# A change to a kernel

A Trainium2 kernel in Tile for eight cores. Each change is traced through the code before it is run; then its result is given, and at the end why.

## The inputs

From the reference program:

~~~python
kernel_name = 'mk_decoder_postln_d1_seqx_r4_0e3bf9'
~~~

The reference program's inputs, by name, type and shape, before any split over the cores:

~~~text
x: bfloat16 [8, 112, 512]
ctx_512: bfloat16 [8, 375, 128]
L0_attn_wq_down: bfloat16 [384, 512]
L0_attn_wq_up: bfloat16 [2048, 384]
L0_attn_wq_rope: bfloat16 [1024, 384]
L0_attn_q_norm_w: bfloat16 [384]
L0_attn_wkv_down: bfloat16 [128, 512]
L0_attn_kv_norm_w: bfloat16 [128]
L0_attn_wkv_up: bfloat16 [4096, 128]
L0_attn_wk_rope: bfloat16 [64, 512]
L0_attn_wo: bfloat16 [512, 2048]
L0_xattn_Wq: bfloat16 [512, 512]
L0_xattn_Wkv_expand: bfloat16 [1024, 128]
L0_xattn_Wout: bfloat16 [512, 512]
L0_ffn_gate_w: bfloat16 [512, 16]
L0_ffn_gate_b: bfloat16 [16]
L0_ffn_ew1: bfloat16 [16, 512, 128]
L0_ffn_eb1: bfloat16 [16, 128]
L0_ffn_ew2: bfloat16 [16, 128, 512]
L0_ffn_eb2: bfloat16 [16, 512]
L0_ffn_sw1: bfloat16 [2, 512, 2048]
L0_ffn_sb1: bfloat16 [2, 2048]
L0_ffn_sw2: bfloat16 [2, 2048, 512]
L0_ffn_sb2: bfloat16 [2, 512]
~~~

## The kernel

This version passes the check below.

~~~python
import contextlib
import math
import numpy as np
import concourse.bass as bass
import concourse.tile as tile
from concourse import mybir
from concourse.masks import make_causal_mask, make_identity
from concourse.libnrt import PhysicalAddress, get_dma_mask_from_physical, logical_to_physical_core_id
BF = mybir.dt.bfloat16
F16 = mybir.dt.float16
F32 = mybir.dt.float32
ACT = mybir.ActivationFunctionType
ALU = mybir.AluOpType
AX = mybir.AxisListType
POOL = mybir.EngineType.Pool
T = 112
D = 512
ALL = ("core_a", "core_b", "hbm")
QUAD = ("core_b", "hbm")
NEG = -1.0e30
ARMS = 512
MANUAL = {mybir.EngineType.SP, mybir.EngineType.Activation, mybir.EngineType.DVE, mybir.EngineType.PE}
def input_shard_spec():
    return {
        "x": (ALL, None, None),
        "ctx_512": (ALL, None, None),
        "L0_attn_wq_up": (QUAD, None),
        "L0_attn_wq_rope": (QUAD, None),
        "L0_attn_wkv_up": (QUAD, None),
        "L0_attn_wo": (None, QUAD),
        "L0_xattn_Wq": (QUAD, None),
        "L0_xattn_Wkv_expand": (QUAD, None),
        "L0_xattn_Wout": (None, QUAD),
        "L0_ffn_sw1": ("hbm", None, None),
        "L0_ffn_sw2": ("hbm", None, None),
        "L0_ffn_ew1": ("hbm", None, None),
        "L0_ffn_ew2": ("hbm", None, None),
        "L0_ffn_sb1": ("hbm", None),
        "L0_ffn_eb1": ("hbm", None),
    }
def _consts():
    inv = 1.0 / 10000.0 ** (np.arange(0, 64, 2, dtype=np.float64) / 64)
    fr = np.outer(np.arange(T), inv)
    rope = np.zeros((128, 2 * T + 96), np.float32)
    ct, sn = np.cos(fr).T, np.sin(fr).T
    for h in range(2):
        for two in range(2):
            rows = slice(64 * two + 32 * h, 64 * two + 32 * h + 32)
            rope[rows, 0:T] = ct
            rope[rows, T : 2 * T] = -sn if two else sn
    rope[:T, 2 * T : 2 * T + 32] = np.cos(fr)
    rope[:T, 2 * T + 32 : 2 * T + 64] = -np.sin(fr)
    rope[:T, 2 * T + 64 : 2 * T + 96] = np.sin(fr)
    return rope
def _peers(arm):
    base = arm.logical - arm.logical % 8
    out = []
    for r in range(8):
        pa = PhysicalAddress.from_phys(logical_to_physical_core_id(base + r, arm.node_id_4, trn_type="TRN2"))
        out.append((pa, get_dma_mask_from_physical(arm.pa.phys, pa.phys)))
    return out
def kernel(tc, ins, outs):
    nc = tc.nc
    out = outs[0]
    I = {k.replace("L0_", ""): v for k, v in ins.items()}
    V, S, P, G = nc.vector, nc.scalar, nc.tensor, nc.gpsimd
    rdram = nc.inline_tensor(_consts(), name="krope")
    with contextlib.ExitStack() as st:
        pool = st.enter_context(tc.tile_pool(name="sb", bufs=1))
        wk = st.enter_context(tc.tile_pool(name="wk", bufs=2))
        dpool = st.enter_context(tc.tile_pool(name="dr", bufs=1, space=bass.MemoryType.DRAM))
        pmm = st.enter_context(tc.tile_pool(name="pmm", bufs=3, space=bass.MemoryType.PSUM))
        ptp = st.enter_context(tc.tile_pool(name="ptp", bufs=2, space=bass.MemoryType.PSUM))
        pac = st.enter_context(tc.tile_pool(name="pac", bufs=1, space=bass.MemoryType.PSUM))
        def sb(shape, name, dt=BF):
            return pool.tile(shape, dt, name=name)
        def mm_t():
            return pmm.tile([128, 512], F32, name="mmp", tag="mm")
        def tp_t(dt=BF):
            return ptp.tile([128, 512 if dt == F32 else 1024], dt, name="tpp", tag="tp")
        def tm_t():
            return pmm.tile([128, 1024], BF, name="mmb", tag="mm")
        def acc_t(tag):
            return pac.tile([128, 512], F32, name="acc" + tag, tag="acc" + tag)
        def wide_t(tag):
            return pac.tile([128, 1024], BF, name="wide" + tag, tag="acc" + tag)
        def rows_t():
            return [acc_t("0a"), acc_t("0b")]
        def halves(out, lhsT, rhs, start=False, stop=False):
            for h in range(2):
                P.matmul(out[h][0:T, 0:256], lhsT, rhs[:, 256 * h : 256 * h + 256], start=start, stop=stop)
        S.preload_act_table_set("natural_log_exp_and_others")
        every = [sb([T, n, D], f"every{n}{i}") for i, n in enumerate((2, 2, 4))]
        rows_of = [every[(0, 1, 2, 2)[r // 2]][:, r if r < 2 else r - 2 if r < 4 else r - 4, :] for r in range(8)]
        st.enter_context(tc.manual_schedule(engines=MANUAL))
        ident = sb([128, 128], "ident")
        mask = sb([T, T], "mask")
        rope = sb([128, 2 * T + 96], "rope", F32)
        xs = sb([T, D], "xs")
        wqd = sb([128, 3, 512], "wqd")
        wkd = sb([128, 2, 512], "wkd")
        nwb = sb([T, 512], "nwb")
        nwr = sb([1, 512], "nwr")
        ctx = sb([T, 128], "ctx")
        gw = sb([128, 4, 16], "gw")
        gb = sb([T, 16], "gb")
        bia = sb([24, 128], "bia")
        b2 = sb([18, 512], "b2")
        sw1 = [sb([128, 4, 1024], f"sw1_{q}") for q in range(2)]
        sw2 = [sb([128, 8, 512], f"sw2_{q}") for q in range(2)]
        ew1 = sb([128, 8, 512], "ew1")
        ew2 = sb([128, 8, 512], "ew2")
        wqr = sb([128, 2, 384], "wqr")
        wos = sb([128, 4, 512], "wos")
        xwq = sb([128, 4, 128], "xwq")
        xwo = sb([128, 4, 128], "xwo")
        xwkv = sb([128, 2, 128], "xwkv")
        mineC = sb([128, 1280], "mineC", F16)
        scr = sb([1, 2], "scr", F16)
        wkvu = sw2[0][:].rearrange("p a b -> p (a b)")[:, 0:1024].rearrange("p (k c) -> p k c", k=8)
        wqu = sw2[1][:].rearrange("p a b -> p (a b)")[:, 0:1536].rearrange("p (k c) -> p k c", k=4)
        def load_ffn():
            nc.sync.dma_start(scr[:], agC[0:1, 0, 0:2])
            for q in range(2):
                for a in range(2):
                    src = I["ffn_sw1"][0, 256 * a : 256 * a + 256, q * 1024 : (q + 1) * 1024]
                    nc.sync.dma_start(sw1[q][:, 2 * a : 2 * a + 2, :], src.rearrange("(p two) h -> p two h", two=2))
            for q in range(2):
                src = I["ffn_sw2"][0, q * 1024 : (q + 1) * 1024, :].rearrange("(j p) d -> p j d", p=128)
                nc.sync.dma_start(sw2[q][:], src)
            nc.sync.dma_start(
                ew1[:].rearrange("p e (a r) -> p (e a) r", a=2), I["ffn_ew1"].rearrange("e (a p two) h -> p (e a) (two h)", a=2, two=2)
            )
            nc.sync.dma_start(ew2[:], I["ffn_ew2"].rearrange("e p d -> p e d"))
        nc.sync.dma_start(xs[:], I["x"][0, :, :])
        nc.sync.dma_start(wqd[:, 0, :], I["attn_wq_down"][0:128, :])
        nc.sync.dma_start(wqd[:, 1, :], I["attn_wq_down"][128:256, :])
        nc.sync.dma_start(wqd[:, 2, :], I["attn_wq_down"][256:384, :])
        nc.sync.dma_start(wkd[:, 0, :], I["attn_wkv_down"][:, :])
        nc.sync.dma_start(wkd[0:64, 1, :], I["attn_wk_rope"][:, :])
        nc.sync.dma_start(wkvu, I["attn_wkv_up"].rearrange("(h p) c -> p h c", p=128))
        nc.sync.dma_start(wqr[:], I["attn_wq_rope"].rearrange("(c p) f -> p c f", p=128))
        nc.sync.dma_start(wqu, I["attn_wq_up"].rearrange("(h p) c -> p h c", p=128))
        nc.sync.dma_start(rope[0:T, 2 * T :], rdram[0:T, 2 * T :])
        nc.sync.dma_start(rope[:, 0 : 2 * T], rdram[:, 0 : 2 * T])
        nc.sync.dma_start(wos[:], I["attn_wo"].rearrange("(j p) c -> p j c", p=128))
        def load_small():
            nc.sync.dma_start(xwq[:], I["xattn_Wq"].rearrange("p (k c) -> p k c", k=4))
            nc.sync.dma_start(xwkv[:], I["xattn_Wkv_expand"].rearrange("(k p) c -> p k c", p=128))
            nc.sync.dma_start(xwo[:], I["xattn_Wout"].rearrange("(k p) c -> p k c", p=128))
            nc.sync.dma_start(ctx[:], I["ctx_512"][0, 0:T, :])
            nc.sync.dma_start(bia[0:16, :], I["ffn_sb1"].rearrange("s (j p) -> (s j) p", p=128))
            nc.sync.dma_start(bia[16:24, :], I["ffn_eb1"][:, :])
            nc.sync.dma_start(
                gw[:].rearrange("p (a two) e -> p a (two e)", a=2), I["ffn_gate_w"].rearrange("(a p two) e -> p a (two e)", a=2, two=2)
            )
            nc.sync.dma_start(gb[:], I["ffn_gate_b"].rearrange("(o e) -> o e", o=1).broadcast_to([T, 16]))
            nc.sync.dma_start(b2[0:16, :], I["ffn_eb2"][:, :])
            nc.sync.dma_start(b2[16:18, :], I["ffn_sb2"][:, :])
        cosT = rope[:, 0:T]
        sinT = rope[:, T : 2 * T]
        cosN = rope[0:T, 2 * T : 2 * T + 32]
        sinN = rope[0:T, 2 * T + 32 : 2 * T + 96]
        warm = wk.tile([128, 512], BF, name="warm", bufs=1)
        V.memset(warm[:], 0.0)
        make_identity(nc, ident[:])
        nc.gpsimd.dma_start(nwr[:, 0:384], I["attn_q_norm_w"].rearrange("(o e) -> o e", o=1))
        nc.gpsimd.dma_start(nwr[:, 384:512], I["attn_kv_norm_w"].rearrange("(o e) -> o e", o=1))
        make_causal_mask(nc, mask[:], NEG)
        tp = tp_t(F32)
        def busy(out, n):
            for _ in range(n):
                P.matmul(out[:, 0:512], warm[:, 0:128], warm[:], start=True, stop=True)
        busy(tp, 4)
        def const(name, val):
            t = sb([128, 1], name, F32)
            V.memset(t[:], val)
            return t
        ones = sb([1, T], "ones")
        V.memset(ones[:], 1.0)
        eps6 = const("eps6", 1e-6)
        eps5 = const("eps5", 1e-5)
        euler = const("euler", math.e)
        lsc = const("lsc", -0.5 * math.log(192.0))
        krr = sb([T, 4, 2, 2, 32], "krr", F16)
        V.memset(krr[:], 0.0)
        v33 = sb([T, 16, 33], "v33", F16)
        V.memset(v33[:, :, 32:33], 1.0)
        comb = sb([T, 18], "comb")
        V.memset(comb[:], 1.0)
        id16 = sb([128, 128], "id16", F16)
        V.tensor_copy(id16[:], ident[:])
        a1 = [sb([128, 2, 3, 128], f"a1_{i}", F16) for i in range(4)]
        a2 = [sb([128, 2048], f"a2_{i}", F16) for i in range(4)]
        bo = [sb([128, 2048], f"bo_{i}", F16) for i in range(4)]
        agC = sb([128, 4, 1280], "agC", F16)
        x3 = sb([T, D], "x3")
        x2m = sb([128, 4, T], "x2m", F16)
        cx = dpool.tile([8, 2, T], BF, name="cx")
        ypm = sb([128, 4, T], "ypm", F16)
        a1f = [t[:].rearrange("p c ch f -> p (c ch f)") for t in a1]
        def rope_w(s):
            return a1[s][:]
        def abs_w(s):
            return a2[s][:]
        def out_w(s):
            return bo[s][:]
        with tc.collective(
            replica_groups=[list(range(8))],
            shared_outs=[t[:] for t in (*a1[1:], *a2[1:], *bo[1:], agC, x2m, cx, ypm, *every)],
            sems=19,
        ) as cc:
            def piece(arm, src, dst, flip, k):
                pa = _peers(arm)[arm.logical % 8 ^ flip][0]
                return ([src], [bass.Dst(dst, rid=pa.rid, pnc=pa.pnc, write_sem=cc.sems[k].sem)])
            def send(*pieces):
                cc.remote_dma_fused(
                    [bass.RemoteDMATransfer(dma_engine_mask=0xFFFF, pieces=list(pieces), alu_op=bass.HOSTGEN_ALU_COPY)]
                )
            def fan_out(arm, src, dsts, k):
                send(piece(arm, src, dsts[2], 2, k), piece(arm, src, dsts[1], 1, k + 1))
            def forward(arm, src, dst, wait, k, landed, n=16):
                cc.wait_inc(cc.sems[wait], n, acquire=[landed], block_collective=True)
                send(piece(arm, src, dst, 1, k))
            def exchange_queries():
                a2f = [t[:] for t in a2]
                for arm in tc.SwitchCoreId([POOL], n=ARMS):
                    send(piece(arm, a1f[0], a1f[2], 2, 0))
                    send(piece(arm, a1f[0], a1f[1], 1, 1))
                    send(piece(arm, a2f[0][:, 0:1024], a2f[2][:, 0:1024], 2, 3))
                    send(piece(arm, a2f[0], a2f[1], 1, 4))
                    send(piece(arm, a2f[0][:, 1024:2048], a2f[2][:, 1024:2048], 2, 3))
                    forward(arm, a1f[2], a1f[3], 0, 2, a1[2][:])
                    forward(arm, a2f[2], a2f[3], 3, 5, a2f[2], 32)
                for i, buf in enumerate((a1, a2)):
                    cc.wait_inc(cc.sems[3 * i + 1], 16, acquire=[buf[1][:]])
                    cc.wait_inc(cc.sems[3 * i + 2], 16, acquire=[buf[3][:]])
            def exchange_outputs():
                bof = [t[:] for t in bo]
                for arm in tc.SwitchCoreId([POOL], n=ARMS):
                    me = arm.logical % 8
                    fan_out(arm, bof[0], bof, 6)
                    mine, over = agC[:, me % 4, :], agC[:, (me ^ 2) % 4, :]
                    send(piece(arm, mineC[:], mine, 2, 9), piece(arm, mineC[:], mine, 1, 10), piece(arm, mineC[:], mine, 0, 10))
                    forward(arm, bof[2], bof[3], 6, 8, bof[2])
                    forward(arm, over, over, 9, 11, agC[:])
                cc.wait_inc(cc.sems[7], 16, acquire=[bo[1][:]])
                cc.wait_inc(cc.sems[8], 16, acquire=[bo[3][:]])
                cc.wait_inc(cc.sems[10], 32, acquire=[agC[:]])
                cc.wait_inc(cc.sems[11], 16, acquire=[agC[:]])
            tp = tp_t()
            for k in range(4):
                P.transpose(tp[:, k * T : (k + 1) * T], xs[:, k * 128 : (k + 1) * 128], ident[0:T, 0:T])
            xT = sb([128, 4, T], "xT")
            V.tensor_copy(xT[:].rearrange("p k t -> p (k t)"), tp[:, 0 : 4 * T])
            wdT = sb([128, 4, 576], "wdT")
            ps = acc_t("0a")
            ps2 = acc_t("1")
            ps3 = acc_t("0b")
            wtp = {}
            def down_t(j):
                tp = wtp[j] = tm_t() if j < 3 else tp_t()
                n = 64 if j == 4 else 128
                for k in range(4):
                    src = wqd[:, j, k * 128 : (k + 1) * 128] if j < 3 else wkd[0:n, j - 3, k * 128 : (k + 1) * 128]
                    P.transpose(tp[:, k * 128 : k * 128 + n], src, ident[0:n, 0:n])
                tv = tp[:, 0:512].rearrange("p (k n) -> p k n", k=4)
                if j == 4:
                    V.tensor_copy(
                        wdT[:, :, 512:576].rearrange("p k (two i) -> p k two i", two=2),
                        tv[:, :, 0:64].rearrange("p k (i two) -> p k two i", two=2),
                    )
                else:
                    (S.copy if j in (0, 3) else V.tensor_copy)(wdT[:, :, j * 128 : j * 128 + n], tv[:, :, 0:n])
            def down(j):
                o = ps[0:T, j * 128 : (j + 1) * 128] if j < 3 else ps2[0:T, 0:128] if j == 3 else ps3[0:T, 0:64]
                n = 64 if j == 4 else 128
                for k in range(4):
                    P.matmul(o, xT[:, k, :], wdT[:, k, j * 128 : j * 128 + n], start=(k == 0), stop=(k == 3))
            down_t(0)
            down_t(1)
            down_t(2)
            down_t(3)
            down(0)
            down(1)
            down(2)
            down(3)
            down_t(4)
            nps = tp_t(F32)
            P.matmul(nps[0:T, :], ones[:], nwr[:], start=True, stop=True)
            V.tensor_copy(nwb[:], nps[0:T, :])
            down(4)
            def absorb_mm(ch):
                pa = mm_t() if ch < 3 else tm_t()
                for hh in range(4):
                    o = pa[:, hh * 128 : hh * 128 + 128]
                    if ch < 3:
                        P.matmul(o, wqu[:, hh, ch * 128 : (ch + 1) * 128], wkvu[:, 2 * hh, :], start=True, stop=True)
                    else:
                        P.transpose(o, wkvu[:, 2 * hh + 1, :], ident[:])
                return pa
            def absorb_cp(ch, pa, copy):
                copy(a2[0][:, ch * 512 : (ch + 1) * 512], pa[:, 0:512])
            junk = sb([T, 512], "junk")
            ss = sb([T, 2], "ss", F32)
            S.activation(junk[:, 0:384], ps[0:T, 0:384], ACT.Square, scale=1.0 / math.sqrt(384.0), accum_out=ss[:, 0:1])
            kv = ps2[0:T, 0:128]
            S.activation(junk[:, 384:512], kv, ACT.Square, scale=1.0 / math.sqrt(128.0), accum_out=ss[:, 1:2])
            absorb_cp(3, absorb_mm(3), V.tensor_copy)
            tpr = tm_t()
            for i in range(6):
                P.transpose(tpr[:, i * 128 : (i + 1) * 128], wqr[:, i // 3, (i % 3) * 128 : (i % 3 + 1) * 128], ident[:])
            tv = tpr[:, 0:768].rearrange("p (i f two) -> p i two f", i=6, two=2)
            av = a1[0][:].rearrange("p c ch f -> p (c ch) f")
            pa0 = absorb_mm(0)
            lg = sb([T, 2], "lg", F32)
            S.activation(lg[:], ss[:], ACT.Ln, bias=eps6[0:T, :])
            rst = sb([T, 2], "rst", F32)
            S.activation(rst[:, 0:1], lg[:, 0:1], ACT.Exp, scale=-0.5, bias=lsc[0:T, :])
            S.activation(rst[:, 1:2], lg[:, 1:2], ACT.Exp, scale=-0.5)
            S.copy(av.rearrange("p i (two f) -> p i two f", two=2), tv)
            absorb_cp(0, pa0, S.copy)
            qn = sb([T, 384], "qn", F16)
            kvn = sb([T, 128], "kvn", F16)
            V.scalar_tensor_tensor(qn[:], ps[0:T, 0:384], rst[:, 0:1], nwb[:, 0:384], ALU.mult, ALU.mult)
            V.scalar_tensor_tensor(kvn[:], kv, rst[:, 1:2], nwb[:, 384:512], ALU.mult, ALU.mult)
            k1 = sb([T, 2, 32], "k1", F32)
            k2 = sb([T, 2, 32], "k2", F32)
            V.tensor_mul(k1[:], ps3[0:T, 0:64].rearrange("p (two i) -> p two i", two=2), cosN.unsqueeze(1).broadcast_to([T, 2, 32]))
            V.tensor_mul(k2[:, 0, :], ps3[0:T, 32:64], sinN[:, 0:32])
            V.tensor_mul(k2[:, 1, :], ps3[0:T, 0:32], sinN[:, 32:64])
            qcT = sb([128, 3, T], "qcT", F16)
            kvcT = sb([128, T], "kvcT", F16)
            kpad = sb([128, 4, T], "kpad", F16)
            tp = tp_t(F16)
            for j in range(3):
                P.transpose(tp[:, j * T : (j + 1) * T], qn[:, j * 128 : (j + 1) * 128], id16[0:T, 0:T])
            P.transpose(tp[:, 3 * T : 4 * T], kvn[:], id16[0:T, 0:T])
            absorb_cp(1, absorb_mm(1), S.copy)
            absorb_cp(2, absorb_mm(2), S.copy)
            nc.sync.dma_start(scr[:], a2[0][0:1, 1534:1536])
            load_small()
            V.tensor_copy(qcT[:].rearrange("p k t -> p (k t)"), tp[:, 0 : 3 * T])
            V.tensor_copy(kvcT[:], tp[:, 3 * T : 4 * T])
            V.tensor_add(k1[:], k1[:], k2[:])
            for h in range(2):
                V.tensor_copy(krr[:, h, :, h, :], k1[:])
            for h in range(2):
                V.tensor_sub(krr[:, 2 + h, :, h, :], k1[:], krr[:, h, :, h, :])
            maskb = mask[:].unsqueeze(1).broadcast_to([T, 4, T])
            qaT = sb([128, 16, T], "qaT", F16)
            qhi = sb([128, 8, T], "qhi", F16)
            qlo = sb([128, 8, T], "qlo", F16)
            vv = sb([T, 16, 128], "vv", F16)
            tiles = {}
            y = []
            def f2(ap):
                return ap.rearrange("p a b -> p (a b)")
            def vproj(g):
                ps = mm_t()
                P.matmul(ps[0:T, :], kvcT[:], abs_w(g)[:, 1536:2048], start=True, stop=True)
                (V.tensor_copy if g == 3 else S.copy)(f2(vv[:, 4 * g : 4 * g + 4, :]), ps[0:T, :])
            def q_rope_mm(g):
                ps = mm_t()
                for c in range(2):
                    for ch in range(3):
                        P.matmul(ps[:, c * T : (c + 1) * T], rope_w(g)[:, c, ch, :], qcT[:, ch, :], start=(ch == 0), stop=(ch == 2))
                tiles["qr", g] = ps
            def q_rope(g):
                ps = tiles["qr", g]
                t1 = wk.tile([128, 2, T], F32, name="t1")
                t2 = wk.tile([128, 2, T], F32, name="t2")
                V.tensor_mul(t1[:], ps[:, 0 : 2 * T].rearrange("p (c t) -> p c t", c=2), cosT.unsqueeze(1).broadcast_to([128, 2, T]))
                for a, b in ((0, 64), (64, 0)):
                    V.tensor_mul(
                        t2[a : a + 64],
                        ps[b : b + 64, 0 : 2 * T].rearrange("p (c t) -> p c t", c=2),
                        sinT[b : b + 64, :].unsqueeze(1).broadcast_to([64, 2, T]),
                    )
                V.tensor_add(f2(qhi[:, 2 * g : 2 * g + 2, :]), f2(t1[:]), f2(t2[:]))
                tiles["t", g] = t1, t2
            def q_low(g):
                t1, t2 = tiles["t", g]
                V.tensor_sub(f2(t1[:]), f2(t1[:]), f2(qhi[:, 2 * g : 2 * g + 2, :]))
                V.tensor_add(f2(qlo[:, 2 * g : 2 * g + 2, :]), f2(t1[:]), f2(t2[:]))
            def q_abs_mm(g):
                ps = mm_t()
                for j in range(4):
                    for ch in range(3):
                        P.matmul(
                            ps[:, j * T : (j + 1) * T],
                            abs_w(g)[:, ch * 512 + j * 128 : ch * 512 + (j + 1) * 128],
                            qcT[:, ch, :],
                            start=(ch == 0),
                            stop=(ch == 2),
                        )
                tiles["qa", g] = ps
            def q_abs_cp(g):
                S.copy(f2(qaT[:, 4 * g : 4 * g + 4, :]), tiles["qa", g][:, 0 : 4 * T])
            def q_abs(g):
                q_abs_mm(g)
                q_abs_cp(g)
            def scores(g):
                ps = mm_t()
                P.matmul(ps[0:T, 0 : 4 * T], ident[0:T, 0:T], maskb, start=True, stop=False)
                for j in range(4):
                    P.matmul(ps[0:T, j * T : (j + 1) * T], qaT[:, 4 * g + j, :], kvcT[:], start=False, stop=False)
                for v in range(2):
                    for c in range(2):
                        o = ps[0:T, 2 * c * T : 2 * (c + 1) * T]
                        P.matmul(o, qhi[:, 2 * g + c, :], kpad[:, 2 * v : 2 * v + 2, :], start=False, stop=False)
                for c in range(2):
                    o = ps[0:T, 2 * c * T : 2 * (c + 1) * T]
                    P.matmul(o, qlo[:, 2 * g + c, :], kpad[:, 0:2, :], start=False, stop=(c == 1))
                tiles["s", g] = ps
            def part(kind, g, js, rows, width, dt):
                n = len(js)
                shape = [rows, n] if width == 1 else [rows, n, width]
                t = tiles[kind, g, js[0]] = wk.tile(shape, dt, name=kind if n == 4 else f"{kind}_{js[0]}", bufs=2 if n == 4 else 1)
                return t
            ALL4 = (0, 1, 2, 3)
            def row_max(g, js=ALL4):
                nm = part("nm", g, js, T, 1, F32)
                a, n = js[0], len(js)
                V.tensor_reduce(
                    nm[:],
                    tiles["s", g][0:T, a * T : (a + n) * T].rearrange("p (j k) -> p j k", j=n),
                    AX.X,
                    ALU.max,
                    negate=True,
                )
            def exps(g, js=ALL4):
                ps, nm = tiles["s", g], tiles["nm", g, 0]
                p = part("p", g, js, T, T, F16)
                z = part("z", g, js, T, 1, F32)
                for i, j in enumerate(js):
                    S.activation(
                        p[:, i, :], ps[0:T, j * T : (j + 1) * T], ACT.Exp, bias=nm[:, j : j + 1], accum_out=z[:, i : i + 1]
                    )
            def normalise(g, js=ALL4):
                p, z = tiles["p", g, js[0]], tiles["z", g, js[0]]
                rz = part("rz", g, js, T, 1, F32)
                pn = part("pn", g, js, T, T, F16)
                V.reciprocal(rz[:], z[:])
                V.tensor_mul(pn[:], p[:], rz[:].unsqueeze(2).broadcast_to([T, len(js), T]))
            def transp(g, js=ALL4, copy=V.tensor_copy):
                tp = tp_t(F16)
                n = len(js)
                for i in range(n):
                    P.transpose(tp[0:T, i * T : (i + 1) * T], tiles["pn", g, js[0]][:, i, :], id16[0:T, 0:T])
                pT = part("pT", g, js, T, T, F16)
                copy(f2(pT[:]), tp[0:T, 0 : n * T])
            def pv(g, js=ALL4, copy=S.copy):
                pT = tiles["pT", g, js[0]]
                po = mm_t() if js[0] else acc_t("1")
                n = len(js)
                for i, j in enumerate(js):
                    P.matmul(po[:, i * T : (i + 1) * T], vv[:, 4 * g + j, :], pT[:, i, :], start=True, stop=True)
                oT = part("oT", g, js, 128, T, F16)
                copy(f2(oT[:]), po[:, 0 : n * T])
            def oproj(g, js=ALL4):
                if g == 0:
                    y.extend(rows_t())
                    halves(y, ident[0:T, 0:T], xs, start=True)
                last = g == 3 and js[-1] == 3
                order = [(j, h) for h in range(2) for j in js] if last else [(j, h) for j in js for h in range(2)]
                for j, h in order:
                    P.matmul(
                        y[h][0:T, 0:256],
                        tiles["oT", g, js[0]][:, j - js[0], :],
                        out_w(g)[:, j * 512 + 256 * h : j * 512 + 256 * h + 256],
                        start=False,
                        stop=(last and j == 3),
                    )
            def out_cols(hf):
                tp = wide_t("0a" if hf else "1")
                for hh in range(2):
                    for j in range(4):
                        P.transpose(
                            tp[:, hh * 512 + j * 128 : hh * 512 + (j + 1) * 128],
                            wos[:, j, (2 * hf + hh) * 128 : (2 * hf + hh + 1) * 128],
                            ident[:],
                        )
                return tp
            q_rope_mm(0)
            tp = tp_t(F16)
            for v in range(4):
                P.transpose(tp[:, v * T : (v + 1) * T], krr[:, v].rearrange("p a b c -> p (a b c)"), id16[0:T, 0:T])
            S.copy(kpad[:].rearrange("p k t -> p (k t)"), tp[:, 0 : 4 * T])
            q_abs(0)
            q_rope(0)
            q_low(0)
            scores(0)
            row_max(0)
            exps(0)
            exchange_queries()
            q_rope_mm(1)
            q_rope(1)
            oc = out_cols(0)
            q_abs(1)
            vproj(0)
            q_low(1)
            S.copy(bo[0][:, 0:1024], oc[:])
            oc = out_cols(1)
            normalise(0)
            def late_prep():
                tp = wide_t("0b")
                for k in range(4):
                    P.transpose(tp[:, k * 128 : (k + 1) * 128], xwq[:, k, :], ident[:])
                    P.transpose(tp[:, 512 + k * 128 : 640 + k * 128], xwo[:, k, :], ident[:])
                tq = tp_t()
                for k in range(2):
                    P.transpose(tq[:, k * 128 : (k + 1) * 128], xwkv[:, k, :], ident[:])
                P.transpose(tq[:, 256 : 256 + T], ctx[:], ident[0:T, 0:T])
                P.transpose(tq[:, 384:408], bia[:], ident[0:24, 0:24])
                S.copy(mineC[:, 1024:1280], tq[:, 0:256])
                S.copy(ctxT[:], tq[:, 256 : 256 + T])
                S.copy(b1[:], tq[:, 384:408])
                V.tensor_copy(mineC[:, 0:512], tp[:, 0:512])
                S.copy(mineC[:, 512:1024], tp[:, 512:1024])
            ctxT = sb([128, T], "ctxT")
            b1 = sb([128, 24], "b1", F32)
            xkT = sb([128, 4, T], "xkT", F16)
            def xkeys():
                ps = mm_t()
                for c in range(4):
                    P.matmul(
                        ps[:, c * T : (c + 1) * T],
                        agC[:, c // 2, 1024 + (c % 2) * 128 : 1152 + (c % 2) * 128],
                        ctxT[:],
                        start=True,
                        stop=True,
                    )
                S.activation(f2(xkT[:]), ps[:, 0 : 4 * T], ACT.Copy, scale=1.0 / math.sqrt(32.0))
            def xvals():
                ps = mm_t()
                P.matmul(ps[0:T, :], ctxT[:], agC[:, 2:4, 1024:1280], start=True, stop=True)
                S.copy(v33[:, :, 0:32], ps[0:T, :].rearrange("p (h d) -> p h d", h=16))
            for g in range(1, 3):
                scores(g)
                row_max(g)
                if g == 1:
                    S.copy(bo[0][:, 1024:1536], oc[:, 0:512])
                    V.tensor_copy(bo[0][:, 1536:2048], oc[:, 512:1024])
                    q_rope_mm(g + 1)
                    q_abs_mm(g + 1)
                    transp(g - 1, copy=S.copy)
                    exps(g)
                else:
                    transp(g - 1, copy=S.copy)
                    exps(g)
                    q_rope_mm(g + 1)
                    q_abs_mm(g + 1)
                q_rope(g + 1)
                q_abs_cp(g + 1)
                q_low(g + 1)
                pv(g - 1)
                if g > 1:
                    oproj(g - 2)
                vproj(g)
                normalise(g)
                if g == 1:
                    late_prep()
                    exchange_outputs()
                    load_ffn()
            A, B = (0, 1), (2, 3)
            scores(3)
            row_max(3)
            exps(3, A)
            transp(2)
            vproj(3)
            oproj(1)
            exps(3, B)
            pv(2)
            normalise(3, A)
            transp(3, A)
            oproj(2)
            normalise(3, B)
            transp(3, B)
            pv(3, A)
            xkeys()
            pv(3, B, V.tensor_copy)
            oproj(3, A)
            xvals()
            oproj(3, B)
            def layernorm(yps, nm):
                st6 = sb([T, 2, 6], "st" + nm, F32)
                for h in range(2):
                    V.bn_stats(st6[:, h, :], yps[h][0:T, 0:256])
                mv = sb([T, 2], "mv" + nm, F32)
                V.bn_aggr(mv[:], st6[:])
                neg = sb([T, 1], "neg" + nm, F32)
                V.tensor_scalar_mul(neg[:], mv[:, 0:1], -1.0)
                l = sb([T, 1], "l" + nm, F32)
                S.activation(l[:], mv[:, 1:2], ACT.Ln, bias=eps5[0:T, :])
                rs = sb([T, 1], "rs" + nm, F32)
                S.activation(rs[:], l[:], ACT.Exp, scale=-0.5)
                nmr = sb([T, 1], "nmr" + nm, F32)
                S.activation(nmr[:], neg[:], ACT.Copy, scale=rs[:])
                return mv[:, 0:1], rs, nmr
            def norm(o, yps, stats):
                mu, rs, nmr = stats
                V.tensor_scalar(o[0], yps[0][0:T, 0:256], mu, rs[:], ALU.subtract, ALU.mult)
                S.activation(o[1], yps[1][0:T, 0:256], ACT.Identity, bias=nmr[:], scale=rs[:])
            def norm_hi(yps, nm, table=None):
                stats = layernorm(yps, nm)
                hi = [sb([T, 256], f"hi{nm}_{h}", F16) for h in range(2)]
                norm([hi[0][:], hi[1][:]], yps, stats)
                x32 = sb([T, 2, 256], "x32" + nm, F32)
                for h in range(2):
                    S.activation(x32[:, h, :], yps[h][0:T, 0:256], ACT.Identity, bias=stats[2][:], scale=stats[1][:])
                if table:
                    S.preload_act_table_set(table)
                return hi, x32
            def low(hi, x32, nm):
                lo = [sb([T, 256], f"lo{nm}_{h}", F16) for h in range(2)]
                for h in range(2):
                    V.tensor_sub(lo[h][:], x32[:, h, :], hi[h][:])
                return lo
            def add_rows(parts):
                for i, hl in enumerate(parts):
                    for h in range(2):
                        P.matmul(y[h][0:T, 0:256], id16[0:T, 0:T], hl[h][:], start=(i == 0), stop=False)
            hi1, x32 = norm_hi(y, "1")
            sx = [mm_t() for _ in range(3)]
            def x_mask(o):
                P.matmul(o[0:T, 0 : 4 * T], ident[0:T, 0:T], maskb, start=True, stop=False)
            def x_scores(o, c, j, stop):
                rows = slice(32 * j, 32 * j + 32)
                P.matmul(o[0:T, c * T : (c + 1) * T], qpT[rows, c, :], xkT[rows, c, :], start=False, stop=stop)
            for j in range(3):
                x_mask(sx[j])
            busy(tp_t(F32), 4)
            tp = tp_t(F16)
            for k in range(4):
                P.transpose(
                    tp[:, k * T : (k + 1) * T], hi1[k // 2][:, (k % 2) * 128 : (k % 2 + 1) * 128], id16[0:T, 0:T]
                )
            x1T = sb([128, 4, T], "x1T", F16)
            V.tensor_copy(f2(x1T[:]), tp[:, 0 : 4 * T])
            lo1 = low(hi1, x32, "1")
            qpT = sb([128, 4, T], "qpT", F16)
            busy(tp_t(F32), 2)
            qps = rows_t()
            for c in range(4):
                for k in range(4):
                    P.matmul(
                        qps[c // 2][:, (c % 2) * T : (c % 2 + 1) * T],
                        agC[:, c, k * 128 : (k + 1) * 128],
                        x1T[:, k, :],
                        start=(k == 0),
                        stop=(k == 3),
                    )
                if c % 2:
                    S.copy(f2(qpT[:, c - 1 : c + 1, :]), qps[c // 2][:, 0 : 2 * T])
            busy(tp_t(F32), 1)
            sx.append(acc_t("1"))
            x_mask(sx[3])
            for c in range(4):
                for j in range(4):
                    x_scores(sx[j], c, j, c == 3)
            px = {}
            pTx = {}
            sy = {}
            def x_again(j, o):
                x_mask(o)
                for c in range(4):
                    x_scores(o, c, j, False)
                sy[j] = o
            def x_max(j):
                nm = wk.tile([T, 4], F16 if j in sy else F32, name=f"nmx{j}", bufs=1)
                V.tensor_reduce(
                    nm[:], sx[j][0:T, 0 : 4 * T].rearrange("p (j k) -> p j k", j=4), AX.X, ALU.max, negate=True
                )
                p = px[j] = wk.tile([T, 4, T], F16, name=f"px{j}", bufs=1)
                if j in sy:
                    P.matmul(
                        sy[j][0:T, 0 : 4 * T],
                        id16[0:T, 0:T],
                        nm[:].unsqueeze(2).broadcast_to([T, 4, T]),
                        start=False,
                        stop=True,
                    )
                    S.activation(f2(p[:]), sy[j][0:T, 0 : 4 * T], ACT.Exp)
                else:
                    for c in range(4):
                        S.activation(p[:, c, :], sx[j][0:T, c * T : (c + 1) * T], ACT.Exp, bias=nm[:, c : c + 1])
            def x_transp(j):
                tp = tp_t(F16)
                for c in range(4):
                    P.transpose(tp[0:T, c * T : (c + 1) * T], px[j][:, c, :], id16[0:T, 0:T])
                pT = wk.tile([T, 4, T], F16, name=f"pTx{j}", bufs=1)
                V.tensor_copy(f2(pT[:]), tp[0:T, 0 : 4 * T])
                pTx[j] = pT
            def x_pv(j):
                for c in range(4):
                    h = 4 * c + j
                    P.matmul(po[c // 2][:, h % 8, :], pTx[j][:, c, :], v33[:, h, :], start=True, stop=True)
            sy0 = rows_t()
            x_again(1, sy0[0])
            x_again(2, sy0[1])
            x_max(0)
            x_max(1)
            x_max(2)
            x_max(3)
            busy(tp_t(F32), 1)
            x_transp(0)
            busy(tp_t(F32), 1)
            x_transp(1)
            po = [t[0:T, 0:264].rearrange("p (h d) -> p h d", h=8) for t in (mm_t(), mm_t())]
            x_pv(0)
            busy(tp_t(F32), 1)
            x_transp(2)
            x_pv(1)
            y = rows_t()
            add_rows((hi1, lo1))
            x_transp(3)
            x_pv(2)
            idle = mm_t()
            busy(idle, 2)
            x_pv(3)
            busy(idle, 2)
            xon = sb([T, 16, 32], "xon", F16)
            tps = []
            for u in range(2):
                rz = wk.tile([T, 8], F32, name="rzx")
                V.reciprocal(rz[:], po[u][:, :, 32])
                V.tensor_mul(xon[:, 8 * u : 8 * u + 8, :], po[u][:, :, 0:32], rz[:].unsqueeze(2).broadcast_to([T, 8, 32]))
                busy(idle, 1)
                tp = tp_t(F16)
                for i in range(2):
                    c = 2 * u + i
                    P.transpose(
                        tp[:, i * T : (i + 1) * T], xon[:, 4 * c : 4 * c + 4, :].rearrange("p h d -> p (h d)"), id16[0:T, 0:T]
                    )
                tps.append(tp)
            for u in range(2):
                oT = wk.tile([128, 2, T], F16, name="oTx")
                (V.tensor_copy if u else S.copy)(f2(oT[:]), tps[u][:, 0 : 2 * T])
                for h in range(2):
                    for i in range(2):
                        c = 2 * u + i
                        P.matmul(
                            y[h][0:T, 0:256],
                            oT[:, i, :],
                            agC[:, c, 512 + 256 * h : 768 + 256 * h],
                            start=False,
                            stop=(c == 3),
                        )
            hi2, x32 = norm_hi(y, "2", "gelu_and_others")
            x2T = sb([128, 8, T], "x2T", F16)
            def x2_transposes(e, hl):
                tp = tp_t(F16)
                for k in range(4):
                    P.transpose(tp[:, k * T : (k + 1) * T], hl[k // 2][:].rearrange("t (p two) -> t two p", two=2)[:, k % 2], id16[0:T, 0:T])
                V.tensor_copy(f2(x2T[:, 4 * e : 4 * e + 4, :]), tp[:, 0 : 4 * T])
            busy(idle, 7)
            x2_transposes(0, hi2)
            busy(idle, 2)
            for arm in tc.SwitchCoreId([POOL], n=ARMS):
                send(piece(arm, f2(x2T[:, 0:4, :]), f2(x2m[:]), 1, 12))
            cc.wait_inc(cc.sems[12], 16, acquire=[x2m[:]])
            units = [(0, 0), (0, 4), (0, 8)] + [(1, c) for c in range(0, 24, 4)] + [(0, 12), (0, 16), (0, 20)]
            ys = {}
            hps = {}
            hTs = {}
            def w1(u):
                who, first = units[u]
                xt = x2m if who else x2T
                ps = mm_t()
                for j in range(4):
                    n = first + j
                    for k in range(4):
                        w = sw1[n // 8][:, k, (n % 8) * 128 : (n % 8) * 128 + 128] if n < 16 else ew1[:, n - 16, k * 128 : (k + 1) * 128]
                        P.matmul(ps[:, j * T : (j + 1) * T], w, xt[:, k, :], start=(k == 0), stop=(k == 3))
                hps[u] = ps
            def gelu(u):
                who, first = units[u]
                hT = wk.tile([128, 4, T], BF, name="hT", bufs=4)
                for j in range(4):
                    n = first + j
                    S.activation(hT[:, j, :], hps[u][:, j * T : (j + 1) * T], ACT.Gelu, bias=b1[:, n : n + 1])
                if first >= 16:
                    hg = wk.tile([128, 4, T], BF, name="hG", bufs=4)
                    V.tensor_mul(hg[:], hT[:], cb[:, first - 16 : first - 12, who, :])
                    hT = hg
                hTs[u] = hT
            def w2(u):
                who, first = units[u]
                for j in range(4):
                    n = first + j
                    w = sw2[n // 8][:, n % 8, :] if n < 16 else ew2[:, n - 16, :]
                    if not who:
                        continue
                    for k in range(4):
                        wk_ = w.rearrange("p (a q b) -> p a b q", a=2, b=2)[:, k // 2, k % 2]
                        P.matmul(ys[1][:, k * T : (k + 1) * T], wk_, hTs[u][:, j, :], start=(n == 0 and k == 0), stop=(n == 23 and k == 3))
                if who:
                    return
                for h in range(2):
                    for j in range(4):
                        n = first + j
                        w = sw2[n // 8][:, n % 8, :] if n < 16 else ew2[:, n - 16, :]
                        P.matmul(
                            y[h][0:T, 0:256],
                            hTs[u][:, j, :],
                            w[:, 256 * h : 256 * h + 256],
                            start=(n == 0),
                            stop=(n == 23),
                        )
            w1(0)
            lo2 = low(hi2, x32, "2")
            w1(1)
            w1(2)
            gelu(0)
            gelu(1)
            y = ys[0] = rows_t()
            ys[1] = acc_t("1")
            x2_transposes(1, lo2)
            w2(0)
            ps = tp_t(F32)
            for k in range(8):
                P.matmul(ps[0:T, 0:16], x2T[:, k, :], gw[:, k % 4, :], start=(k == 0), stop=(k == 7))
            gl = sb([T, 16], "gl", F32)
            V.tensor_add(gl[:], ps[0:T, 0:16], gb[:])
            top = sb([T, 8], "top", F32)
            V.max(top[:], gl[:])
            ga = sb([T, 16], "ga", F32)
            V.tensor_scalar(ga[:], gl[:], top[:, 0:1], None, ALU.subtract)
            ge = sb([T, 16], "ge", F32)
            G.tensor_tensor(ge[:], euler[0:T, :].broadcast_to([T, 16]), ga[:], ALU.pow)
            gs = sb([T, 1], "gs", F32)
            V.tensor_reduce(gs[:], ge[:], AX.X, ALU.add)
            gr = sb([T, 1], "gr", F32)
            V.reciprocal(gr[:], gs[:])
            gm = sb([T, 16], "gm", F32)
            V.tensor_scalar(gm[:], gl[:], top[:, 1:2], gr[:], ALU.is_ge, ALU.mult)
            V.tensor_mul(comb[:, 0:16], gm[:], ge[:])
            w1(3)
            gelu(2)
            w2(1)
            cb = sb([128, 8, 2, T], "cb")
            def combine():
                tp = tp_t()
                P.transpose(tp[0:18, 0:T], comb[:], ident[0:T, 0:T])
                cT = sb([18, T], "cT")
                V.tensor_copy(cT[:], tp[0:18, 0:T])
                for arm in tc.SwitchCoreId([POOL], n=ARMS):
                    h = arm.logical % 2
                    send(
                        piece(arm, cT[8 * (1 - h) : 8 * (1 - h) + 8, :], cx[:, 1, :], 1, 13),
                        piece(arm, cT[8 * h : 8 * h + 8, :], cx[:, 0, :], 0, 13),
                    )
                cc.wait_inc(cc.sems[13], 32, acquire=[cx[:]])
                nc.sync.dma_start(
                    cb[:].rearrange("p e w t -> p (e w t)"),
                    cx[:].rearrange("e w t -> (e w t)").rearrange("(o f) -> o f", o=1).broadcast_to([128, 16 * T]),
                )
                return cT
            for u in range(4, 12):
                if u == 6:
                    cT = combine()
                w1(u)
                if u == 6:
                    halves(y, cT[:], b2)
                gelu(u - 1)
                w2(u - 2)
                if u == 10:
                    half = sb([128, 4, T], "half", F16)
                    V.tensor_copy(f2(half[:]), ys[1][:, 0 : 4 * T])
                    for arm in tc.SwitchCoreId([POOL], n=ARMS):
                        send(piece(arm, f2(half[:]), f2(ypm[:]), 1, 14))
                    cc.wait_inc(cc.sems[14], 16, acquire=[ypm[:]])
            gelu(11)
            S.preload_act_table_set("natural_log_exp_and_others")
            w2(10)
            rest = sb([128, 4, T], "rest", F16)
            V.tensor_add(f2(rest[:]), f2(ypm[:]), f2(x2T[:, 0:4, :]))
            for k in range(4):
                o = y[k // 2][0:T, 0:256].rearrange("t (q two) -> t two q", two=2)[:, k % 2]
                P.matmul(o, rest[:, k, :], id16[:], start=False, stop=False)
            w2(11)
            norm([x3[:, 0:256], x3[:, 256:512]], y, layernorm(y, "3"))
            for arm in tc.SwitchCoreId([POOL, mybir.EngineType.SP], n=ARMS):
                pa, m = _peers(arm)[0]
                me = arm.logical % 8
                k = (0, 1, 2, 2)[me // 2]
                cc.remote_dma_fused(
                    [
                        bass.RemoteDMATransfer(
                            dma_engine_mask=m,
                            srcs=[x3[:]],
                            dsts=[bass.Dst(rows_of[me], rid=pa.rid, pnc=pa.pnc, write_sem=cc.sems[16 + k].sem)],
                            alu_op=bass.HOSTGEN_ALU_COPY,
                        )
                    ]
                )
                if me == 0:
                    for k, (a, n) in enumerate(((0, 2), (2, 2), (4, 4))):
                        cc.wait_inc(cc.sems[16 + k], 32, acquire=[every[k][:]])
                        nc.sync.dma_start(out[a : a + n].rearrange("r t d -> t r d"), every[k][:])
~~~

## The check

Each version is built for the chip and then run in the instruction-level simulator with its race detector on. The run must end, and the outputs must be finite and agree with the reference within bounds. A version can fail by a data race, a semaphore race, a deadlock, NaN or inf, wrong values, a read of memory that it has not written, or a refusal by the build. The simulator fills memory that was never written with NaN and refuses most reads of bytes that still belong to an earlier tile. Tile gives a tile its slot at its first write; tiles of one tag take their slots in the order in which the code first writes them, while other ready work may be reordered; a deadlock over slots is found when the kernel is built.

## Change 1, to the kernel above

~~~diff
--- before.py
+++ after.py
@@ -90,8 +90,8 @@
             for h in range(2):
                 P.matmul(out[h][0:T, 0:256], lhsT, rhs[:, 256 * h : 256 * h + 256], start=start, stop=stop)
         S.preload_act_table_set("natural_log_exp_and_others")
-        every = [sb([T, n, D], f"every{n}{i}") for i, n in enumerate((2, 2, 4))]
-        rows_of = [every[(0, 1, 2, 2)[r // 2]][:, r if r < 2 else r - 2 if r < 4 else r - 4, :] for r in range(8)]
+        every = [sb([T, n, D], f"every{n}{i}") for i, n in enumerate((2, 2, 2, 2))]
+        rows_of = [every[r // 2][:, r % 2, :] for r in range(8)]
         st.enter_context(tc.manual_schedule(engines=MANUAL))
         ident = sb([128, 128], "ident")
         mask = sb([T, T], "mask")
@@ -208,7 +208,7 @@
         with tc.collective(
             replica_groups=[list(range(8))],
             shared_outs=[t[:] for t in (*a1[1:], *a2[1:], *bo[1:], agC, x2m, cx, ypm, *every)],
-            sems=19,
+            sems=20,
         ) as cc:
             def piece(arm, src, dst, flip, k):
                 pa = _peers(arm)[arm.logical % 8 ^ flip][0]
@@ -589,14 +589,12 @@
                     V.bn_stats(st6[:, h, :], yps[h][0:T, 0:256])
                 mv = sb([T, 2], "mv" + nm, F32)
                 V.bn_aggr(mv[:], st6[:])
-                neg = sb([T, 1], "neg" + nm, F32)
-                V.tensor_scalar_mul(neg[:], mv[:, 0:1], -1.0)
                 l = sb([T, 1], "l" + nm, F32)
                 S.activation(l[:], mv[:, 1:2], ACT.Ln, bias=eps5[0:T, :])
                 rs = sb([T, 1], "rs" + nm, F32)
                 S.activation(rs[:], l[:], ACT.Exp, scale=-0.5)
                 nmr = sb([T, 1], "nmr" + nm, F32)
-                S.activation(nmr[:], neg[:], ACT.Copy, scale=rs[:])
+                V.tensor_scalar(nmr[:], mv[:, 0:1], rs[:], -1.0, ALU.mult, ALU.mult)
                 return mv[:, 0:1], rs, nmr
             def norm(o, yps, stats):
                 mu, rs, nmr = stats
@@ -787,34 +785,37 @@
                 hTs[u] = hT
             def w2(u):
                 who, first = units[u]
-                for j in range(4):
-                    n = first + j
-                    w = sw2[n // 8][:, n % 8, :] if n < 16 else ew2[:, n - 16, :]
-                    if not who:
-                        continue
-                    for k in range(4):
-                        wk_ = w.rearrange("p (a q b) -> p a b q", a=2, b=2)[:, k // 2, k % 2]
-                        P.matmul(ys[1][:, k * T : (k + 1) * T], wk_, hTs[u][:, j, :], start=(n == 0 and k == 0), stop=(n == 23 and k == 3))
-                if who:
+                if who or first < 16:
+                    for j in range(4):
+                        n = first + j
+                        w = sw2[n // 8][:, n % 8, :] if n < 16 else ew2[:, n - 16, :]
+                        wv = w.rearrange("p (a q b) -> p a b q", a=2, b=2)
+                        for k in range(4):
+                            P.matmul(
+                                ys[who][:, k * T : (k + 1) * T],
+                                wv[:, k // 2, k % 2],
+                                hTs[u][:, j, :],
+                                start=(n == 0 and k == 0),
+                                stop=(n == (23 if who else 15) and k == 3),
+                            )
                     return
                 for h in range(2):
                     for j in range(4):
-                        n = first + j
-                        w = sw2[n // 8][:, n % 8, :] if n < 16 else ew2[:, n - 16, :]
-                        P.matmul(
-                            y[h][0:T, 0:256],
-                            hTs[u][:, j, :],
-                            w[:, 256 * h : 256 * h + 256],
-                            start=(n == 0),
-                            stop=(n == 23),
-                        )
+                        w = ew2[:, first - 16 + j, :]
+                        P.matmul(y[h][0:T, 0:256], hTs[u][:, j, :], w[:, 256 * h : 256 * h + 256], start=False, stop=False)
+                    if first == 20:
+                        for k in (2 * h, 2 * h + 1):
+                            o = y[h][0:T, 0:256].rearrange("t (q two) -> t two q", two=2)[:, k % 2]
+                            P.matmul(o, rest[:, k, :], id16[:], start=False, stop=(k % 2 == 1))
             w1(0)
             lo2 = low(hi2, x32, "2")
             w1(1)
             w1(2)
             gelu(0)
             gelu(1)
-            y = ys[0] = rows_t()
+            y = rows_t()
+            ys[0] = tp_t(F32)
+            rest = sb([128, 4, T], "rest", F16)
             ys[1] = acc_t("1")
             x2_transposes(1, lo2)
             w2(0)
@@ -862,7 +863,7 @@
                     cT = combine()
                 w1(u)
                 if u == 6:
-                    halves(y, cT[:], b2)
+                    halves(y, cT[:], b2, start=True)
                 gelu(u - 1)
                 w2(u - 2)
                 if u == 10:
@@ -871,20 +872,18 @@
                     for arm in tc.SwitchCoreId([POOL], n=ARMS):
                         send(piece(arm, f2(half[:]), f2(ypm[:]), 1, 14))
                     cc.wait_inc(cc.sems[14], 16, acquire=[ypm[:]])
+            part = sb([128, 4, T], "part", F32)
+            V.tensor_add(f2(part[:]), ys[0][:, 0 : 4 * T], f2(x2T[:, 0:4, :]))
             gelu(11)
             S.preload_act_table_set("natural_log_exp_and_others")
             w2(10)
-            rest = sb([128, 4, T], "rest", F16)
-            V.tensor_add(f2(rest[:]), f2(ypm[:]), f2(x2T[:, 0:4, :]))
-            for k in range(4):
-                o = y[k // 2][0:T, 0:256].rearrange("t (q two) -> t two q", two=2)[:, k % 2]
-                P.matmul(o, rest[:, k, :], id16[:], start=False, stop=False)
+            V.tensor_add(f2(rest[:]), f2(part[:]), f2(ypm[:]))
             w2(11)
             norm([x3[:, 0:256], x3[:, 256:512]], y, layernorm(y, "3"))
             for arm in tc.SwitchCoreId([POOL, mybir.EngineType.SP], n=ARMS):
                 pa, m = _peers(arm)[0]
                 me = arm.logical % 8
-                k = (0, 1, 2, 2)[me // 2]
+                k = me // 2
                 cc.remote_dma_fused(
                     [
                         bass.RemoteDMATransfer(
@@ -896,6 +895,6 @@
                     ]
                 )
                 if me == 0:
-                    for k, (a, n) in enumerate(((0, 2), (2, 2), (4, 4))):
+                    for k in range(4):
                         cc.wait_inc(cc.sems[16 + k], 32, acquire=[every[k][:]])
-                        nc.sync.dma_start(out[a : a + n].rearrange("r t d -> t r d"), every[k][:])
+                        nc.sync.dma_start(out[2 * k : 2 * k + 2].rearrange("r t d -> t r d"), every[k][:])
~~~

### Trace

1. The hunks in order.
 - `every` goes from sizes (2, 2, 4) to (2, 2, 2, 2). `rows_of` becomes `every[r // 2][:, r % 2, :]`.
 - `sems` goes from 19 to 20.
 - `layernorm` drops `neg`. `nmr` moves from ScalarE to a VectorE `tensor_scalar`.
 - `w2` sends shared units of `who == 0` into `ys[0]` in transposed layout. Expert units go to `y` with start and stop False, and unit 11 ends with the `rest` matmuls.
 - `ys[0]` becomes a `tp` tile (PSUM, 2 slots), and `rest` is allocated earlier.
 - `halves(y, cT[:], b2, start=True)` at u == 6.
 - `part` (F32) takes `ys[0]` plus `x2T`; `rest` takes `part` plus `ypm`.
 - The final gather uses `k = me // 2` and four waits of 32 on semaphores 16 to 19, with four output DMAs.

2. Shapes and names of `every`. The names become every20, every21, every22 and every23, all distinct. The bytes stay at 8 rows x 512 x 2 = 8 KiB per partition. Row 5 maps to `every[2][:, 1, :]` and row 7 to `every[3][:, 1, :]`. Output rows `2 * k : 2 * k + 2` match. The highest semaphore index is 16 + 3 = 19, inside 20.

3. `nmr`: `V.tensor_scalar(nmr[:], mv[:, 0:1], rs[:], -1.0, ALU.mult, ALU.mult)` gives -mu·rs, the value `norm` needs as a bias. The operands are one fp32 pointer scalar, one immediate and one SBUF input, all starting at partition 0. `rs` comes from ScalarE, and Tile orders that read. Nothing else used `neg`.

4. Does `ys[0]` deadlock the `tp` tag? First writes run: `x2_transposes(0, hi2)`, `x2_transposes(1, lo2)`, `ys[0]` in `w2(0)`, the gate `ps`, and the `tp` in `combine`. `ys[0]` lives until the `part` add after the loop. The other slot goes from the lo2 transposes (released by the x2T copy) to gate `ps` (released by the `gl` add) to `combine` (released by the `cT` copy). Slots come from a free pool, so a held slot does not block the other. Bank count stays 3 + 2 + 3 = 8.

5. Accumulation in `ys[0]`. Unit 0, n=0, k=0 has start=True and clears the bank's bits; k=1..3 then overwrite their own columns because their bits are clear, which is the behaviour the Trainium skill's PSUM page gives for matmuls without `first_mm`. Units 1, 2 and 9 accumulate. The last is `w2(9)` at u = 11, with stop at n=15, k=3. `part` is written after the loop, so all 16 blocks are in. The add has one PSUM input and one SBUF input, legal on VectorE.

6. Layout of `ys[0]`. Row q of block k is d = 256·(k//2) + 2q + k%2. `x2T` uses `"t (p two) -> t two p"` over `hl[k // 2]`, the same index. `ypm` is the partner's `half` in that layout too. The sums agree, and rounding to F16 happens once in `rest`, as before.

7. `y`. The first write is now `halves(..., start=True)` at u = 6, in two separate banks over partitions 0 to 111. `w2(10)` runs after the loop and `w2(11)` later, both with start=False on set bits. In unit 11, h=0 takes k=0,1 and h=1 takes k=2,3, matching the old `y[k // 2]`. `rest` is written before `w2(11)`. The last stop covers odd columns only, but `scores` already ends with stop on one half and reads both.

8. Does `part = sb(...)` break the helper `part`? The helper is called only from `row_max`, `exps`, `normalise`, `transp` and `pv`, all traced before the rebinding. No later call exists, so the name is harmless.

9. The gather counts. Each core sends with `dma_engine_mask=m`, where `m` comes from `get_dma_mask_from_physical(arm.pa.phys, pa.phys)`, unlike the other sends, which fix 0xFFFF and count 16 each. In the passing code the waits were `cc.wait_inc(cc.sems[16 + k], 32, ...)` for groups of 2, 2 and 4 senders. Semaphore 16 receives from cores 0 and 1, semaphore 17 from 2 and 3, semaphore 18 from 4, 5, 6 and 7, and all three waits are 32.

10. This disagreement must be resolved. If every sender gave 16, semaphore 18 would reach 64, and its wait of 32 could be met by any two of the four. The output DMA would then read `every[2]` rows still being written, which the race detector would flag. The passing version did not fail so. The four senders 4 to 7 must therefore total 32 together, for example 8 each through a narrower mask to core 0, while 0 to 3 give 16 each. The body of the mask function is not printed; the total follows from the constants.

11. After the change, `me // 2` puts cores 4 and 5 on semaphore 18 and cores 6 and 7 on semaphore 19. The mask and payload [T, 512] of each sender are unaltered, so semaphores 18 and 19 share the same total of 32, about 16 each. Both waits still ask for 32, 64 in all. However the 32 splits, at least one of the two waits cannot be met. No other line increments semaphores 18 or 19: the other sends use indices 0 to 14.

12. Consequence. On core 0, k=0 and k=1 reach 32 and store rows 0 to 3. At k=2 the semaphore stops at 16, the wait never ends, and the stores of rows 4 to 7 are never issued. This does not depend on schedule.

13. Weighing. The FFN restructuring, slot use, `nmr` and naming close. The gather counts do not: halving the sender group on the far cores while keeping 32 leaves a wait short. The remaining uncertainty is the unseen mask, but the passing (2, 2, 4) grouping with a uniform 32 pins it. The forecast is a hang on core 0 in the final gather.

Verdict before the run: it deadlocks (chance of passing: 14 in 100).

### Result

The version deadlocked.

~~~text
concourse.bass_interp.DeadlockException: Deadlock detected!
 Core 0 deadlocked waiting for Sem97 (barrier_Pool_Activation_PE_DVE_SP_release), sem=0 is_ge 1 in instruction I-20320
 Core 0 deadlocked waiting for Sem97 (barrier_Pool_Activation_PE_DVE_SP_release), sem=0 is_ge 1 in instruction I-20322
~~~

## Trying a fix

Step 11 found this fault. The message names only core 0's barrier Sem97, I-20320 and I-20322, not semaphores 18 and 19; that their short waits hold the release is likely. Those two need 16 each, likely 8 per sender, while semaphores 16 and 17 keep 32.

~~~diff
--- before.py
+++ after.py
@@ -897,4 +897,4 @@
                 if me == 0:
                     for k in range(4):
-                        cc.wait_inc(cc.sems[16 + k], 32, acquire=[every[k][:]])
+                        cc.wait_inc(cc.sems[16 + k], 32 if k < 2 else 16, acquire=[every[k][:]])
                         nc.sync.dma_start(out[2 * k : 2 * k + 2].rearrange("r t d -> t r d"), every[k][:])
~~~

Cores 4 and 5 supply 16 on semaphore 18, and cores 6 and 7 supply 16 on semaphore 19, so every announced count is reached and all four stores can run. The risk is an unequal split of the old 32 over the four senders, since the mask function is not printed. A value fault behind the deadlock is also possible, but the traced arithmetic of `ys[0]`, `part` and `rest` agrees. Chance of passing: 90 in 100.

The patched version passed the check.

The run confirms 16 as the total on semaphores 18 and 19; it was not run on a chip. It does not show the 8 per sender; that stays a guess, because the mask function is not printed. The try called it only likely that the short waits held the barrier. The patch changes these two counts alone and the deadlock is gone, so they did. The patch cures the fault: each store still waits for both of its senders. It gives up no part of the change.

## Why change 1 failed

The deciding rule is that a declared count must not exceed what the senders of its group add. It may be smaller only where the increments left out are ordered after the wait or after the counted increments, and where the reader does not need their bytes. It comes from the code and the tools' settled behaviour: the store that reads the acquired buffer waits for that count, and so does the end of the kernel. Before the change, cores 4 to 7 shared one semaphore, and their sum met its 32. On a chip the missing count would never come either, so that is a hang too (not run).

The trace in hindsight. The forecast was right, and steps 9 to 11 decided it. Step 6's "as before" is wrong in one detail: this core's own shared half used to reach `y` in fp32 and is now also rounded to F16 in `rest`; the bounds allow it. Step 12's "the wait never ends" is loose: `cc.wait_inc` holds nothing there, the dependent store does.

Step 10 inferred the total of 32 from the passing constants and gave 8 per sender only as an example, because the mask function is not printed; the passing 16 for k = 2 and 3 agrees with both. Steps 3 to 8 closed the `nmr`, `tp` slot, `ys[0]`, `y` and `part` questions. The patched version keeps all those lines, so the simulator accepts them; for a chip that settles nothing.

To carry over. When a change regroups senders over completion semaphores, recount what each sender adds through its engine mask. Declare no more than the new group adds, and where the reader needs every sender's bytes and nothing orders the increments, as here, declare the whole sum. In a kernel that passes, a uniform constant over such groups of unequal size shows that the senders do not add equal counts.
